# Hand-over from the level-1 phase to the levels-2/3 phase: store waits, start-up zeroing and its semaphores

A Trainium2 kernel in raw Bass, reviewed for correctness before it was run.

## The reference

~~~python
import numpy as np
import jax
import jax.numpy as jnp
def _softmax(x, axis=-1):
    return jax.nn.softmax(x, axis=axis)
def _gelu(x):
    return jax.nn.gelu(x, approximate=True)
def _silu(x):
    return jax.nn.silu(x)
def _sigmoid(x):
    return jax.nn.sigmoid(x)
def _layernorm(x, axis=-1, eps=1e-5):
    m = jnp.mean(x, axis=axis, keepdims=True)
    v = jnp.var(x, axis=axis, keepdims=True)
    return (x - m) / jnp.sqrt(v + eps)
def _scatter_add(tgt, idx, src, axis=0):
    return tgt.at[idx].add(src)
def _segment_sum(src, seg, n):
    return jax.ops.segment_sum(src, seg, n)
kernel_name = 'mk_conv_preact_d2_conv_nchw64_a99eca'
def setup_inputs(seed: int = 0):
    np.random.seed(seed)
    _w = jnp.asarray
    def _rec_inputs():
        import jax
        import jax.numpy as jnp
        _gk = jax.random.key(seed)
        x = 7.22e-05 + 1 * jax.random.normal(jax.random.fold_in(_gk, 1), (8, 64, 128, 128), jnp.float32)
        return x
    x = _rec_inputs()
    def _L0_conv_setup():
        import jax, jax.numpy as jnp
        import numpy as np
        ATT = 16
        SK = 3
        LK = 13
        LEVELS = 4
        B, C, H, W = (8, 64, 128, 128)
        OUT = 64
        def _conv(x, w, b=None, pad=0, dil=1):
            y = jax.lax.conv_general_dilated(x, w, (1, 1), [(pad, pad), (pad, pad)], rhs_dilation=(dil, dil), dimension_numbers=('NCHW', 'OIHW', 'NCHW'))
            return y if b is None else y + b[None, :, None, None]
        def _conv1x1(x, w, b):
            return jnp.einsum('oc,bchw->bohw', w, x) + b[None, :, None, None]
        def _conv_att2(x, kg_w1, kg_b1, kg_w2, kg_b2, lk_filter, fus_w, fus_b):
            b = x.shape[0]
            f_att, f_idt = (x[:, :ATT], x[:, ATT:])
            pooled = f_att.mean(axis=(2, 3))
            hdn = jax.nn.gelu(pooled @ kg_w1.T + kg_b1, approximate=False)
            ker = (hdn @ kg_w2.T + kg_b2).reshape(b, ATT, 1, SK, SK)
            def dyn(xi, ki):
                return jax.lax.conv_general_dilated(xi[None], ki, (1, 1), [(SK // 2, SK // 2)] * 2, dimension_numbers=('NCHW', 'OIHW', 'NCHW'), feature_group_count=ATT)[0]
            out_dk = jax.vmap(dyn)(f_att, ker)
            out_lk = _conv(f_att, lk_filter, pad=LK // 2)
            out = jnp.concatenate([out_lk + out_dk, f_idt], axis=1)
            return _conv1x1(out, fus_w, fus_b)
        def _msdam(x, ds_w3, ds_b3, ds_w1, ds_b1, kg_w1, kg_b1, kg_w2, kg_b2, lk_filter, fus_w, fus_b, fin_w, fin_b):
            att = lambda t: _conv_att2(t, kg_w1, kg_b1, kg_w2, kg_b2, lk_filter, fus_w, fus_b)
            feats = []
            for i in range(LEVELS):
                y = x
                if i > 0:
                    k = 2 ** i
                    bb, cc, hh, ww = y.shape
                    y = y.reshape(bb, cc, hh // k, k, ww // k, k).mean(axis=(3, 5))
                    d = 2 * (i + 1) + 1
                else:
                    d = 1
                y = jax.nn.relu(_conv(y, ds_w3[i], ds_b3[i], pad=d, dil=d))
                y = _conv1x1(y, ds_w1[i], ds_b1[i])
                feats.append(y)
            out = att(feats[0])
            for i in range(1, LEVELS):
                k = 2 ** i
                out = out + jnp.repeat(jnp.repeat(att(feats[i]), k, axis=2), k, axis=3)
            return _conv1x1(out, fin_w, fin_b)
        key = jax.random.key(seed)
        ks = jax.random.split(key, 8)
        def rn(k, shape, fan_in):
            return jax.random.normal(k, shape, jnp.float32) / np.float32(np.sqrt(fan_in))
        return {'x': jax.random.normal(ks[0], (B, C, H, W), jnp.float32), 'ds_w3': rn(ks[1], (LEVELS, C, C, 3, 3), C * 9), 'ds_b3': jnp.zeros((LEVELS, C), jnp.float32), 'ds_w1': rn(ks[2], (LEVELS, C, C), C), 'ds_b1': jnp.zeros((LEVELS, C), jnp.float32), 'kg_w1': rn(ks[3], (ATT // 2, ATT), ATT), 'kg_b1': jnp.zeros((ATT // 2,), jnp.float32), 'kg_w2': rn(ks[4], (ATT * SK * SK, ATT // 2), ATT // 2), 'kg_b2': jnp.zeros((ATT * SK * SK,), jnp.float32), 'lk_filter': rn(ks[5], (ATT, ATT, LK, LK), ATT * LK * LK), 'fus_w': rn(ks[6], (C, C), C), 'fus_b': jnp.zeros((C,), jnp.float32), 'fin_w': rn(ks[7], (OUT, C), C), 'fin_b': jnp.zeros((OUT,), jnp.float32)}
    _L0_conv_all = _L0_conv_setup()
    _L0_conv_in = {k: v for k, v in _L0_conv_all.items() if k in ('ds_w3', 'ds_b3', 'ds_w1', 'ds_b1', 'kg_w1', 'kg_b1', 'kg_w2', 'kg_b2', 'lk_filter', 'fus_w', 'fus_b', 'fin_w', 'fin_b', )}
    del _L0_conv_all
    def _L1_conv_setup():
        import jax, jax.numpy as jnp
        import numpy as np
        from jax import lax
        DN = ('NCHW', 'OIHW', 'NCHW')
        key = jax.random.key(seed)
        ks = jax.random.split(key, 7)
        B, IC, OC, H, W = (8, 64, 64, 128, 128)
        return {'x': jax.random.normal(ks[0], (B, IC, H, W), jnp.float32), 'w3': jax.random.normal(ks[1], (OC, IC, 3, 3), jnp.float32) * 0.05, 'b3': jax.random.normal(ks[2], (OC,), jnp.float32) * 0.05, 'w5': jax.random.normal(ks[3], (OC, IC, 5, 5), jnp.float32) * 0.05, 'b5': jax.random.normal(ks[4], (OC,), jnp.float32) * 0.05, 'wr': jax.random.normal(ks[5], (OC, 10, 1, 1), jnp.float32) * 0.1, 'br': jax.random.normal(ks[6], (OC,), jnp.float32) * 0.05}
    _L1_conv_all = _L1_conv_setup()
    _L1_conv_in = {k: v for k, v in _L1_conv_all.items() if k in ('w3', 'b3', 'w5', 'b5', 'wr', 'br', )}
    del _L1_conv_all
    return {
        "x": x,
        "L0_conv_ds_w3": _L0_conv_in["ds_w3"],
        "L0_conv_ds_b3": _L0_conv_in["ds_b3"],
        "L0_conv_ds_w1": _L0_conv_in["ds_w1"],
        "L0_conv_ds_b1": _L0_conv_in["ds_b1"],
        "L0_conv_kg_w1": _L0_conv_in["kg_w1"],
        "L0_conv_kg_b1": _L0_conv_in["kg_b1"],
        "L0_conv_kg_w2": _L0_conv_in["kg_w2"],
        "L0_conv_kg_b2": _L0_conv_in["kg_b2"],
        "L0_conv_lk_filter": _L0_conv_in["lk_filter"],
        "L0_conv_fus_w": _L0_conv_in["fus_w"],
        "L0_conv_fus_b": _L0_conv_in["fus_b"],
        "L0_conv_fin_w": _L0_conv_in["fin_w"],
        "L0_conv_fin_b": _L0_conv_in["fin_b"],
        "L1_conv_w3": _L1_conv_in["w3"],
        "L1_conv_b3": _L1_conv_in["b3"],
        "L1_conv_w5": _L1_conv_in["w5"],
        "L1_conv_b5": _L1_conv_in["b5"],
        "L1_conv_wr": _L1_conv_in["wr"],
        "L1_conv_br": _L1_conv_in["br"],
    }
def reference(x, L0_conv_ds_w3, L0_conv_ds_b3, L0_conv_ds_w1, L0_conv_ds_b1, L0_conv_kg_w1, L0_conv_kg_b1, L0_conv_kg_w2, L0_conv_kg_b2, L0_conv_lk_filter, L0_conv_fus_w, L0_conv_fus_b, L0_conv_fin_w, L0_conv_fin_b, L1_conv_w3, L1_conv_b3, L1_conv_w5, L1_conv_b5, L1_conv_wr, L1_conv_br):
    import jax
    import jax.numpy as jnp
    def _L0_conv_ref(x, ds_w3, ds_b3, ds_w1, ds_b1, kg_w1, kg_b1, kg_w2, kg_b2, lk_filter, fus_w, fus_b, fin_w, fin_b):
        import jax, jax.numpy as jnp
        import numpy as np
        ATT = 16
        SK = 3
        LK = 13
        LEVELS = 4
        B, C, H, W = (8, 64, 128, 128)
        OUT = 64
        def _conv(x, w, b=None, pad=0, dil=1):
            y = jax.lax.conv_general_dilated(x, w, (1, 1), [(pad, pad), (pad, pad)], rhs_dilation=(dil, dil), dimension_numbers=('NCHW', 'OIHW', 'NCHW'))
            return y if b is None else y + b[None, :, None, None]
        def _conv1x1(x, w, b):
            return jnp.einsum('oc,bchw->bohw', w, x) + b[None, :, None, None]
        def _conv_att2(x, kg_w1, kg_b1, kg_w2, kg_b2, lk_filter, fus_w, fus_b):
            b = x.shape[0]
            f_att, f_idt = (x[:, :ATT], x[:, ATT:])
            pooled = f_att.mean(axis=(2, 3))
            hdn = jax.nn.gelu(pooled @ kg_w1.T + kg_b1, approximate=False)
            ker = (hdn @ kg_w2.T + kg_b2).reshape(b, ATT, 1, SK, SK)
            def dyn(xi, ki):
                return jax.lax.conv_general_dilated(xi[None], ki, (1, 1), [(SK // 2, SK // 2)] * 2, dimension_numbers=('NCHW', 'OIHW', 'NCHW'), feature_group_count=ATT)[0]
            out_dk = jax.vmap(dyn)(f_att, ker)
            out_lk = _conv(f_att, lk_filter, pad=LK // 2)
            out = jnp.concatenate([out_lk + out_dk, f_idt], axis=1)
            return _conv1x1(out, fus_w, fus_b)
        def _msdam(x, ds_w3, ds_b3, ds_w1, ds_b1, kg_w1, kg_b1, kg_w2, kg_b2, lk_filter, fus_w, fus_b, fin_w, fin_b):
            att = lambda t: _conv_att2(t, kg_w1, kg_b1, kg_w2, kg_b2, lk_filter, fus_w, fus_b)
            feats = []
            for i in range(LEVELS):
                y = x
                if i > 0:
                    k = 2 ** i
                    bb, cc, hh, ww = y.shape
                    y = y.reshape(bb, cc, hh // k, k, ww // k, k).mean(axis=(3, 5))
                    d = 2 * (i + 1) + 1
                else:
                    d = 1
                y = jax.nn.relu(_conv(y, ds_w3[i], ds_b3[i], pad=d, dil=d))
                y = _conv1x1(y, ds_w1[i], ds_b1[i])
                feats.append(y)
            out = att(feats[0])
            for i in range(1, LEVELS):
                k = 2 ** i
                out = out + jnp.repeat(jnp.repeat(att(feats[i]), k, axis=2), k, axis=3)
            return _conv1x1(out, fin_w, fin_b)
        return _msdam(x, ds_w3, ds_b3, ds_w1, ds_b1, kg_w1, kg_b1, kg_w2, kg_b2, lk_filter, fus_w, fus_b, fin_w, fin_b)
    def _L1_conv_ref(x, w3, b3, w5, b5, wr, br):
        import jax, jax.numpy as jnp
        import numpy as np
        from jax import lax
        DN = ('NCHW', 'OIHW', 'NCHW')
        y3 = lax.conv_general_dilated(x, w3, (1, 1), 'SAME', dimension_numbers=DN) + b3[None, :, None, None]
        y5 = lax.conv_general_dilated(x, w5, (1, 1), 'SAME', dimension_numbers=DN) + b5[None, :, None, None]
        B, C, H, W = y3.shape
        P = jnp.pad(y3, ((0, 0), (0, 0), (1, 1), (1, 1)))
        shifts = [P[:, :, 2 - sw:2 - sw + H, 2 - sh:2 - sh + W] for sh in range(3) for sw in range(3)]
        stacked = jnp.stack([y5] + shifts, axis=2)
        out = jnp.einsum('bcghw,cg->bchw', stacked, wr[:, :, 0, 0]) + br[None, :, None, None]
        return out
    def _gn(v, G=32, eps=1e-5):
        B_, C_, H_, W_ = v.shape
        g = v.reshape(B_, G, C_ // G, H_, W_)
        m = jnp.mean(g, axis=(2, 3, 4), keepdims=True)
        s = jnp.var(g, axis=(2, 3, 4), keepdims=True)
        return ((g - m) / jnp.sqrt(s + eps)).reshape(v.shape)
    def _ln_c(v, eps=1e-6):
        m = jnp.mean(v, axis=1, keepdims=True)
        s = jnp.var(v, axis=1, keepdims=True)
        return (v - m) / jnp.sqrt(s + eps)
    def _ln_t(v, eps=1e-5):
        m = jnp.mean(v, axis=-1, keepdims=True)
        s = jnp.var(v, axis=-1, keepdims=True)
        return (v - m) / jnp.sqrt(s + eps)
    def _to_tokens(v):
        B_, C_, H_, W_ = v.shape
        return v.reshape(B_, C_, H_ * W_).transpose(0, 2, 1)
    def _from_tokens(t, like):
        B_, C_, H_, W_ = like.shape
        return t.transpose(0, 2, 1).reshape(B_, C_, H_, W_)
    x = x + _L0_conv_ref(_gn(x), L0_conv_ds_w3, L0_conv_ds_b3, L0_conv_ds_w1, L0_conv_ds_b1, L0_conv_kg_w1, L0_conv_kg_b1, L0_conv_kg_w2, L0_conv_kg_b2, L0_conv_lk_filter, L0_conv_fus_w, L0_conv_fus_b, L0_conv_fin_w, L0_conv_fin_b)
    x = x + _L1_conv_ref(_gn(x), L1_conv_w3, L1_conv_b3, L1_conv_w5, L1_conv_b5, L1_conv_wr, L1_conv_br)
    return x
_drawn_inputs = setup_inputs
def setup_inputs(seed=0):
    import zlib
    import numpy as np
    out = dict(_drawn_inputs(seed))
    spreads = {'L0_conv_ds_b3': (0.0, 0.1),
     'L0_conv_ds_b1': (0.0, 0.1),
     'L0_conv_kg_b1': (0.0, 0.1),
     'L0_conv_kg_b2': (0.0, 0.1),
     'L0_conv_fus_b': (0.0, 0.1),
     'L0_conv_fin_b': (0.0, 0.1)}
    factors = {'L1_conv_b3': 5.014, 'L1_conv_b5': 8.0}
    for name, (base, spread) in spreads.items():
        noise = np.random.default_rng([zlib.crc32(name.encode()), seed]).standard_normal(out[name].shape)
        drawn = base * np.exp(spread * noise) if base else spread * noise
        out[name] = jnp.asarray(drawn.astype(out[name].dtype))
    for name, factor in factors.items():
        out[name] = (out[name] * factor).astype(out[name].dtype)
    return out
~~~

## The kernel before

This version passed the check below.

Parts that the change does not touch are left out, as marked.

~~~python
from contextlib import ExitStack
import numpy as np
import concourse.bass as bass
from concourse import mybir
F32 = mybir.dt.float32
F32R = mybir.dt.float32r
ALU = mybir.AluOpType
ACT = mybir.ActivationFunctionType
AX = mybir.AxisListType
P = 128
B, C, H, W = 8, 64, 128, 128
ATT = 16
NI = C - ATT
LK = 13
LEVELS = 4
EPS = 1e-5
NPAIR = H // 2
NPB, NCB = 7, 4
DYN = [(pb, cb) for pb in (2, 3, 4) for cb in (1, 2)]
ND = len(DYN)
NSTAT = NPB * NCB - ND
SIDE = {1: 64, 2: 32, 3: 16}
DIL = {1: 5, 2: 7, 3: 9}
# ... lines 24 to 27 left out
PIX = [(dr, dc) for dr in range(2) for dc in range(4)]
# ... lines 29 to 41 left out
def conv_kernel(nc, x, w3t, w1t, w1, b3, b1, kgw1t, kgb1, kgw2, kgb2, lkt, fus, fusb, fint, finb,
                c3t, c5t, c3b, c5b, wr, wrt, br, tapmask, chmask, slotmask, groupavg, out):
    zs = nc.dram_tensor("z_level1", (B, C, NPAIR, W // 2), F32)
    zs2 = nc.dram_tensor("z_levels23", (B, C, H // 4, W // 4), F32)
    xs = nc.dram_tensor("x_layer1", (B, P, NPAIR, W), F32)
    es = nc.dram_tensor("edges", (B, P, 256), F32)
    fs = nc.dram_tensor("features", (B, P, 4, NPAIR, 9), F32)
    cs = nc.dram_tensor("conv5_weights", (P, 15 * P), F32)
    with ExitStack() as ctx:
        def sb(name, shape, dt=F32, stack=ctx):
            return stack.enter_context(nc.sbuf_tensor(name, shape, dt))
        spent = []
        def sem(name, stack=ctx):
            handle = nc.alloc_semaphore(name)
# ... lines 56 to 61 left out
        def psum(name, shape):
            return ctx.enter_context(nc.psum_tensor(name, shape, F32))
# ... lines 64 to 142 left out
        DSTEPS = 6
# ... lines 144 to 157 left out
        GSTEPS = 6
# ... lines 159 to 207 left out
        plen = {lv: SIDE[lv] + DIL[lv] + (SIDE[lv] + DIL[lv]) % 2 for lv in SIDE}
        p2 = sb("p2", [P, B, half[2], SIDE[2]], stack=st1)
        w3h = sb("w3h", [P, 3, 9, P], F32R, stack=st1)
        w3l = sb("w3l", [P, 3, 9, P], F32R, stack=st1)
# ... lines 212 to 224 left out
        with ExitStack() as st:
            def s1(name):
                return sem("p1_" + name, st)
            D1, S1, N1 = DIL[1], SIDE[1], half[1]
            NB1, NQ1 = N1 // 2, S1 // 4
            LEN1 = prow[1] * plen[1] + 2 * D1
            xc = sb("xc", [P, 2, 8, W], stack=st)
            pl1 = sb("pl1", [P, prow[1], S1], stack=st)
            nh = sb("nh1", [P, LEN1], F32R, stack=st)
            nl = sb("nl1", [P, LEN1], F32R, stack=st)
            rf = sb("rf1", [P, 2, 512], stack=st)
            rh = sb("rh1", [P, N1, S1 + 8], F32R, stack=st)
            rl = sb("rl1", [P, N1, S1 + 8], F32R, stack=st)
            fh = sb("fh1", [P, N1 + 6, NQ1 + 4], F32R, stack=st)
            fl = sb("fl1", [P, N1 + 6, NQ1 + 4], F32R, stack=st)
# ... lines 240 to 271 left out
            l1_z, l1_ld, l1_lw = s1("l1_z"), s1("l1_ld"), s1("l1_lw")
            t5_d, t5_st = s1("t5_d"), s1("t5_st")
            steps = Steps(s1("l1_s"), 200)
            def g(sh, sw):
# ... lines 276 to 291 left out
            NLD, NLATE = 16 * len(loads), 16 * len(late)
# ... lines 293 to 301 left out
            NA_G = 3 + 3 * 8
            NA_N, NA_P = 7, 13
            NX = 8
            NCH = S1 // 16
            QF, QL, QY = 3, 5, 6
            Q = QY + 4
# ... lines 308 to 331 left out
            l_l = s1("l_l")
            zst = s1("zst")
            ps_lk = ps_edge
            def nview(a, r0, r1):
                return a[:, D1:D1 + prow[1] * plen[1]].rearrange("p (r c) -> p r c", c=plen[1])[:, r0:r1, 0:S1]
            def prep_at(k, last):
                return [] if last else [(0, 1), (2, 3), (4,), ()][k]
            with nc.Block() as block:
                @block.sync
                def _(sp):
# ... lines 342 to 346 left out
                    sp.sem_inc(l_l, 1)
                    sp.sem_inc(zst, 16)
                    def prep(i):
                        with sp.Fori(0, NX // 2) as t:
# ... lines 351 to 359 left out
                        sp.dma_start(pl1[0:C, D1 + N1:N1 + 2 * D1, :], pl1[C:P, D1:2 * D1, :]).then_inc(halo, 16)
                        sp.dma_start(pl1[C:P, 0:D1, :], pl1[0:C, N1:D1 + N1, :]).then_inc(halo, 16)
                    def store(i):
                        sp.wait_ge(qfree, 2 + Q * (i + 1))
                        alone(sp)
                        for r in range(2):
                            sp.dma_start(zs.ap()[i, :, N1 * r:N1 * r + N1, :],
                                         z1[r * C:r * C + C, :, :]).then_inc(zst, 16)
                    prep(0)
                    with sp.Fori(0, B - 1) as i:
                        prep(i + 1)
                        store(i)
                    store(B - 1)
                    sp.wait_ge(t5_d, 1)
                    sp.dma_start(cs.ap(), tile5.rearrange("p a b c -> p (a b c)")).then_inc(t5_st, 16)
                    sp.wait_ge(t5_st, 16)
                    sp.wait_ge(zst, 16 + 32 * B)
                @block.gpsimd
                def _(pool):
                    def filter_low(dr, dc):
                        q = slot(dr, dc) * ATT
                        pool.tensor_tensor(lk_l[:, :, :, q:q + ATT], lk_part(dr, dc),
                                           lk_h[:, :, :, q:q + ATT].bitcast(F32), ALU.subtract).then_inc(s_lo, 1)
                    def prep_chunk(i, c):
                        pool.wait_ge(xc_full[c % 2], 32 * (NX // 2 * i + c // 2 + 1))
                        v = xc[:, c % 2, :, :].rearrange("p (r a) (c b) -> p r a c b", a=2, b=2)
                        quad_sum(pool, pl1[:, D1 + 4 * c:D1 + 4 * c + 4, :], lambda a, b: v[:, :, a, :, b], p_acc,
                                 i * (2 * NX + 2) + 2 * c).then_inc(pl_done, 1)
                    def prep_rest(i):
                        pool.wait_ge(pl_done, 2 + NX * (i + 1))
                        v = pl1[:, D1:D1 + N1, :].rearrange("p (r a) (c b) -> p r a c b", a=2, b=2)
                        quad_sum(pool, p2[:, bass.ds(i, 1), :, :].rearrange("p i r c -> p (i r) c"),
                                 lambda a, b: v[:, :, a, :, b], p_acc, i * (2 * NX + 2) + 2 * NX).then_inc(p2_done, 1)
                    def norm(i):
                        for k, (r0, r1) in enumerate(pieces):
                            pool.wait_ge(n_h, NCH * i + k + 1)
                            pool.tensor_tensor(nview(nl, r0, r1), pl1[:, r0:r1, :], nview(nh, r0, r1).bitcast(F32),
                                               ALU.subtract).then_inc(n_l, 1)
                    def body(i, last, first=False):
                        pool.wait_ge(n_l, NCH * (i + 1))
                        alone(pool)
                        for k in range(NCH):
                            pool.wait_ge(r_h, NCH * i + k + 1)
                            r = slice(8 * k, 8 * k + 8)
                            pool.tensor_tensor(rl[:, r, 2:2 + S1],
                                               rf[:, k % 2, :].rearrange("p (r c) -> p r c", c=S1),
                                               rh[:, r, 2:2 + S1].bitcast(F32), ALU.subtract).then_inc(r_l, 1)
                            for c in prep_at(k, last):
                                prep_chunk(i + 1, c)
# ... lines 409 to 414 left out
                        if not last:
                            for c in range(NX - 3, NX):
                                prep_chunk(i + 1, c)
                            prep_rest(i + 1)
                            norm(i + 1)
                    pool.memset(lks, 0.0).then_inc(s_zero, 1)
                    pool.memset(idt, 0.0).then_inc(s_zero, 1)
                    pool.memset(zeros[:, :], 0.0).then_inc(a_p, 1)
                    for t in (nh, nl):
                        pool.memset(t[:, 0:D1].bitcast(F32), 0.0).then_inc(a_p, 1)
                        pool.memset(t[:, D1:D1 + prow[1] * plen[1]].bitcast(F32).rearrange(
                            "p (r c) -> p r c", c=plen[1])[:, :, S1:plen[1]], 0.0).then_inc(a_p, 1)
                        pool.memset(t[:, LEN1 - D1:LEN1].bitcast(F32), 0.0).then_inc(a_p, 1)
                    for c in range(NX):
                        prep_chunk(0, c)
                    prep_rest(0)
                    norm(0)
                    for t in (rh, rl):
                        pool.memset(t[:, :, 0:2].bitcast(F32), 0.0).then_inc(a_p, 1)
                        pool.memset(t[:, :, 2 + S1:8 + S1].bitcast(F32), 0.0).then_inc(a_p, 1)
# ... lines 435 to 442 left out
                def _(act):
                    def norm(i, k):
                        r0, r1 = pieces[k]
                        act.wait_ge(n_f, NCH * i + k + 1)
# ... lines 447 to 454 left out
                    def body(i, last, first=False):
# ... lines 456 to 493 left out
                        if not last:
                            for k in range(NCH):
                                norm(i + 1, k)
                    def load_w3(k):
                        for r in range(2):
# ... lines 499 to 518 left out
                    for k in range(NCH):
                        norm(0, k)
                    act.wait_ge(a_s, 2)
                    load_w3(1)
# ... lines 523 to 529 left out
                def _(dve):
# ... lines 531 to 535 left out
                    def prep_rest(i):
# ... lines 537 to 552 left out
                        dve.wait_ge(p2_done, i + 1)
                    def norm(i, k):
                        r0, r1 = pieces[k]
                        dve.tensor_scalar(pl1[:, r0:r1, :], pl1[:, r0:r1, :], coef[:, 0:1], coef[:, 1:2],
# ... lines 557 to 665 left out
                    def body(i, last, first=False):
# ... lines 667 to 704 left out
                        sums.done(dve.tensor_reduce(rsum[:, 0:1], rs[:, :], AX.X, ALU.add))
                        dve.wait_ge(zst, 16 + 32 * i)
                        for k in range(3):
                            plain(i, k)
# ... lines 709 to 742 left out
                        if not last:
                            norm(i + 1, 0)
                            norm(i + 1, 1)
                        for p in range(4):
                            dve.wait_ge(qful, Q * i + QY + p + 1)
# ... lines 748 to 753 left out
                            if p < 2 and not last:
                                norm(i + 1, 2 + p)
                        if last:
                            edge_bias()
# ... lines 758 to 778 left out
                    for k in range(NCH):
                        norm(0, k)
                    dve.wait_ge(s_late, NLATE)
                    body(0, False, True)
# ... lines 783 to 786 left out
                def _(pe):
                    def plain(i, k):
# ... lines 789 to 792 left out
                        product(pe, ps_q[:, u % 2, :].rearrange("p (r c) -> p r c", c=S1), idt_h[:, 0, :],
                                idt_l[:, 0, :], rh[v], rl[v], True, True).then_inc(qful, 1)
                    def body(i, last, first=False):
                        for k in range(NCH):
                            pe.wait_ge(n_l, NCH * i + k + 1)
                            pe.wait_ge(mfree, NCH * i + k + 1)
                            for t in range(9):
                                o0 = (8 * k + (t // 3) * D1) * plen[1] + (t % 3) * D1
                                vh, vl = (a[:, o0:o0 + 8 * plen[1]].rearrange("p (r c) -> p r c", c=plen[1])
                                          [:, :, 0:S1] for a in (nh, nl))
                                mm = product(pe, ps_main[:, k % 2, :].rearrange("p (r c) -> p r c", c=S1),
# ... lines 804 to 816 left out
                        for j, (dr, dc) in enumerate(PIX):
                            a = 112 - ATT * slot(dr, dc)
                            for hf in range(2):
                                v = (slice(hf * C, hf * C + C), slice(dr, None, 2), slice(dc, dc + 4 * NQ1 + 5, 4))
                                w = (v[0], 0, slice(a, a + P))
                                mm = product(pe, ps_q[:, 1 - hf, 0:NB1 * (NQ1 + 2)].rearrange("p (n q) -> p n q", q=NQ1 + 2),
                                             fa_h[w], fa_l[w], rh[v], rl[v], j == 0, j == 7)
                                if j == 7:
                                    mm.then_inc(qful, 1)
# ... lines 826 to 863 left out
                        mm = pe.matmul(ps_q[:, 1, 0:1], fin_s, fusb_s, start=False, stop=(lv == LEVELS - 1))
                    mm.then_inc(s_mm, 1)
                    group_mean_pe(pe, stats, 0, avg)
                    group_var_pe(pe, stats, 0, avg)
                    pe.wait_ge(a_s, 2)
                    pe.wait_ge(a_p, NA_N)
                    body(0, False, True)
                    with pe.Fori(1, B - 1) as i:
                        body(i, False)
                    body(B - 1, True)
        G = 2
        NG = B // G
        with ExitStack() as st:
            def s1(name):
                return sem("pb_" + name, st)
            order = (3, 2)
            NB = {lv: half[lv] // 2 for lv in order}
            NQ = {lv: SIDE[lv] // 4 for lv in order}
            LEN = {lv: prow[lv] * plen[lv] + 2 * DIL[lv] for lv in order}
            pl = {lv: sb(f"pl{lv}", [P, G, prow[lv], SIDE[lv]], stack=st) for lv in order}
            nh = {lv: sb(f"nh{lv}", [P, G, LEN[lv]], F32R, stack=st) for lv in order}
            nl = {lv: sb(f"nl{lv}", [P, G, LEN[lv]], F32R, stack=st) for lv in order}
            rh = {lv: sb(f"rh{lv}", [P, G, half[lv], SIDE[lv] + 8], F32R, stack=st) for lv in order}
            rl = {lv: sb(f"rl{lv}", [P, G, half[lv], SIDE[lv] + 8], F32R, stack=st) for lv in order}
            TOP = {2: 0, 3: half[2] + 3}
            NJ = TOP[3] + half[3]
            fjh = sb("fjh", [P, G, NJ + 6, NQ[2] + 4], F32R, stack=st)
            fjl = sb("fjl", [P, G, NJ + 6, NQ[2] + 4], F32R, stack=st)
            fh = {lv: fjh[:, :, TOP[lv]:TOP[lv] + half[lv] + 6, 0:NQ[lv] + 4] for lv in order}
            fl = {lv: fjl[:, :, TOP[lv]:TOP[lv] + half[lv] + 6, 0:NQ[lv] + 4] for lv in order}
            z = {lv: sb(f"z{lv}", [P, 2, G, half[lv], SIDE[lv]], stack=st) for lv in order}
            KB = {lv: NB[lv] * NQ[lv] for lv in order}
            AT = {2: 0, 3: KB[2]}
            KJ = KB[2] + KB[3]
# ... lines 898 to 902 left out
            flat = stat[:, :, :].rearrange("p a b -> p (a b)")
            coefs = flat[:, 0:4 * B].rearrange("p (l k b) -> p l k b", l=2, k=2)
            cg = flat[:, 4 * B:4 * B + 4 * G].rearrange("p (l k b) -> p l k b", l=2, k=2)
            items = [(lv, j) for lv in order for j in range(G)]
            NI1 = len(items)
            convs = [(3, None, ps_stat[:, 0:G * half[3] * SIDE[3]])] + [(2, j, ps_main[:, j, :]) for j in range(G)]
            relus = [(0, slice(j * 128, j * 128 + 128)) for j in range(G)] + [(1 - j, slice(0, 512)) for j in range(G)]
            rf_used = (0, 0, 0, G)
            QI, QY = 4, 4 + NI1
            Q = QY + 8
            ps_j = ps_edge[:, 0:G * NJ * NQ[2]].rearrange("p (g n q) -> p g n q", g=G, q=NQ[2])
            ps_lk = {lv: ps_j[:, :, TOP[lv]:TOP[lv] + half[lv], 0:NQ[lv]] for lv in order}
            made = [0, 1, NI1 - 1, G]
            cf_s = s1("cf")
            p_acc = s1("p_acc")
            zero = s1("zero")
            nzero = s1("nzero")
            cg_s = s1("cg_s")
            s3 = s1("s3")
            n_i = s1("n_i")
            halo = {lv: s1(f"halo{lv}") for lv in order}
            n_h, n_l = s1("n_h"), s1("n_l")
            main = s1("main")
            mfree = s1("mfree")
            r_h = s1("r_h")
            r_l = s1("r_l")
            qful, qfree = s1("qful"), s1("qfree")
            f_h, f_z = s1("f_h"), s1("f_z")
            pooled_s, chain, hdn_s, ker_s = s1("pooled"), s1("chain"), s1("hdn"), s1("ker")
            dyn = Steps(s1("dyn"), NI1 * DSTEPS)
            z_up = s1("z_up")
# ... lines 934 to 936 left out
            l_l = s1("l_l")
            zst = s1("zst")
            def nview(a, lv):
                d, n, m = DIL[lv], prow[lv], plen[lv]
                return a[lv][:, :, d:d + n * m].rearrange("p g (r c) -> p g r c", c=m)[:, :, :, 0:SIDE[lv]]
            def tiles_of(k):
                if k == NI1 - 1:
                    return lk_mid(lk_h), lk_mid(lk_l)
                return (t[:, k % G, :, :].rearrange("p (b c) m -> p b (c m)", b=3) for t in (dt_h, dt_l))
            with nc.Block() as block:
                @block.sync
                def _(sp):
# ... lines 949 to 951 left out
                    sp.sem_inc(l_l, 2)
                    sp.sem_inc(zst, 16)
                    sp.sem_inc(z_up, 1)
                    def halos(g):
                        for k, lv in enumerate(order):
                            sp.wait_ge(n_i, NI1 * g + G * (k + 1))
                            alone(sp)
                            d, n2 = DIL[lv], half[lv]
                            m = min(d, n2)
                            for j in range(G):
                                sp.dma_start(pl[lv][0:C, j, d + n2:d + n2 + m, :],
                                             pl[lv][C:P, j, d:d + m, :]).then_inc(halo[lv], 16)
                                sp.dma_start(pl[lv][C:P, j, d - m:d, :],
                                             pl[lv][0:C, j, d + n2 - m:d + n2, :]).then_inc(halo[lv], 16)
                    def store(g):
                        sp.wait_ge(z_up, 1 + 2 * G * (g + 1))
                        alone(sp)
                        for j in range(G):
                            for r in range(2):
                                sp.dma_start(zs2.ap()[G * g + j, :, half[2] * r:half[2] * r + half[2], :],
                                             z[2][r * C:r * C + C, g % 2, j, :, :]).then_inc(zst, 16)
                    sp.wait_ge(zero, 2)
                    halos(0)
                    for g in range(NG):
                        if g:
                            store(g - 1)
                        if g + 1 < NG:
                            halos(g + 1)
                    store(NG - 1)
                    sp.wait_ge(zst, 16 + 32 * G * NG)
                @block.gpsimd
                def _(pool):
                    def sums3(g):
                        v = p2[:, bass.ds(G * g, G), :, :].rearrange("p g (r a) (c b) -> p g r a c b", a=2, b=2)
                        quad_sum(pool, pl[3][:, :, DIL[3]:DIL[3] + half[3], :], lambda a, b: v[:, :, :, a, :, b],
                                 p_acc, 2 * g).then_inc(s3, 1)
                    def norm(g):
                        for k, lv in enumerate(order):
                            pool.wait_ge(n_h, 2 * g + k + 1)
                            for j in range(G):
                                pool.tensor_tensor(nview(nl, lv)[:, j], pl[lv][:, j, :, :],
                                                   nview(nh, lv)[:, j].bitcast(F32), ALU.subtract).then_inc(n_l, 1)
                    def body(g, last):
                        for k, (lv, j) in enumerate(items):
                            pool.wait_ge(r_h, NI1 * g + k + 1)
                            s, (b, c) = SIDE[lv], relus[k]
                            pool.tensor_tensor(rl[lv][:, j, :, 2:2 + s],
                                               rf[:, b, c].rearrange("p (r c) -> p r c", c=s),
                                               rh[lv][:, j, :, 2:2 + s].bitcast(F32), ALU.subtract).then_inc(r_l, 1)
                        if not last:
                            pool.wait_ge(n_l, NI1 * (g + 1))
                            alone(pool)
                            sums3(g + 1)
                        pool.wait_ge(qfree, 2 + Q * g + 4)
                        alone(pool)
                        for lv in order:
                            n, q = half[lv], NQ[lv]
                            for t in (fh[lv], fl[lv]):
                                for j in range(G):
                                    pool.memset(t[0:C, j, 3:3 + n, 1:2].bitcast(F32), 0.0).then_inc(f_z, 1)
                                    pool.memset(t[C:P, j, 3:3 + n, 1 + q:2 + q].bitcast(F32), 0.0).then_inc(f_z, 1)
                        pool.wait_ge(f_z, 8 * G * (g + 1))
                        alone(pool)
                        if not last:
                            norm(g + 1)
                    for lv in order:
                        pool.memset(pl[lv][:, :, :, :], 0.0).then_inc(zero, 1)
                    pool.wait_ge(zero, 2)
                    sums3(0)
                    for t in (rh[3], rl[3], rh[2], rl[2], fjh, fjl):
                        pool.memset(t[:, :, :, :].bitcast(F32), 0.0).then_inc(zero, 1)
                    pool.wait_ge(zero, 8)
                    norm(0)
                    for g in range(NG):
                        body(g, g == NG - 1)
                @block.scalar
                def _(act):
                    def norm(g):
                        for k, lv in enumerate(order):
                            act.wait_ge(halo[lv], 32 * G * (g + 1))
                            for j in range(G):
                                ins = act.activation(nview(nh, lv)[:, j], pl[lv][:, j, :, :], ACT.Identity)
                            ins.then_inc(n_h, 1)
                    def relu(g, k):
                        lv, j = items[k]
                        act.wait_ge(main, 3 * g + (1 if lv == 3 else 2 + j))
                        act.wait_ge(r_l, 2 * G + NI1 * g + rf_used[k])
                        b, c = relus[k]
# ... lines 1040 to 1052 left out
                        act.wait_ge(lk_f, g + 1)
                        for lv in order:
                            for hf in range(2):
                                act.activation(lh[:, hf, :, AT[lv]:AT[lv] + KB[lv]].rearrange(
                                    "p g (n q) -> p g n q", q=NQ[lv]), ps_lk[lv][:, :, NB[lv] * hf:NB[lv] * (hf + 1), :],
                                    ACT.Identity).then_inc(l_h, 1)
                    def body(g, prev):
                        if g is not None:
                            for k in range(NI1 - 1):
                                relu(g, k)
                        if prev is not None:
                            filtered(prev)
                        if g is None:
                            return
                        relu(g, NI1 - 1)
                        features(g, 0)
                        chain_act(act, g, NI1, chain, hdn_s)
                        features(g, 1)
                        if g + 1 < NG:
                            norm(g + 1)
                    act.wait_ge(nzero, 4)
                    norm(0)
                    for g in range(NG):
                        body(g, g - 1 if g else None)
                    body(None, NG - 1)
                @block.vector
                def _(dve):
                    def norm(g):
                        dve.tensor_copy(cg[:, :, :, :].rearrange("p l k b -> p (l k) b"),
                                        coefs[:, :, :, :].rearrange("p l k b -> p (l k) b")[:, :, bass.ds(G * g, G)]
                                        ).then_inc(cg_s, 1)
                        dve.wait_ge(cg_s, g + 1)
                        dve.wait_ge(s3, g + 1)
                        for k, lv in enumerate(order):
                            for j in range(G):
                                dst = pl[lv][:, j, DIL[lv]:DIL[lv] + half[lv], :]
                                src = dst if lv == 3 else p2[:, bass.ds(G * g + j, 1), :, :].rearrange(
                                    "p g r c -> p (g r) c")
                                dve.tensor_scalar(dst, src, cg[:, k, 0, j:j + 1], cg[:, k, 1, j:j + 1], ALU.subtract,
                                                  ALU.mult).then_inc(n_i, 1)
                    def r_high(g, k):
                        lv, j = items[k]
                        dve.wait_ge(mfree, 2 * G + NI1 * g + k + 1)
                        s, (b, c) = SIDE[lv], relus[k]
                        dve.tensor_copy(rh[lv][:, j, :, 2:2 + s],
                                        rf[:, b, c].rearrange("p (r c) -> p r c", c=s)).then_inc(r_h, 1)
                    def features(g, k):
# ... lines 1100 to 1111 left out
                    def plain(g, k):
                        lv, j = items[k]
                        dve.wait_ge(qful, Q * g + QI + k + 1)
                        dve.tensor_copy(z[lv][:, g % 2, j, :, :].rearrange("p a b -> p (a b)"),
                                        ps_q[:, k % 2, 0:half[lv] * SIDE[lv]]).then_inc(qfree, 1)
                    def filtered(g):
                        dve.wait_ge(l_h, 4 * g + 4)
# ... lines 1119 to 1135 left out
                    def upsample(g):
                        dve.wait_ge(qfree, 2 + Q * (g + 1))
                        for r in range(2):
                            for j in range(G):
                                v = z[2][:, g % 2, j, r::2, :].rearrange("p a (b c) -> p a b c", c=2)
                                zz = z[3][:, g % 2, j, :, :].unsqueeze(3).to_broadcast([P, half[3], SIDE[3], 2])
                                dve.tensor_tensor(v, v, zz, ALU.add).then_inc(z_up, 1)
                    def body(g, prev):
# ... lines 1144 to 1158 left out
                        if g + 1 < NG:
                            dve.wait_ge(n_l, NI1 * (g + 1))
                            norm(g + 1)
                        chain_taps_dve(dve, g, NI1, chain, ker_s)
                        features(g, 1)
                        if g > 1:
                            dve.wait_ge(zst, 16 + 32 * G * (g - 1))
                        for k in range(NI1):
                            plain(g, k)
                        dve.wait_ge(ker_s, g + 1)
                        dyn.start(g)
                        for k in made:
                            if k == G:
                                dve.wait_ge(dt_f, g + 1)
                            dynamic_tiles(dve, dyn, kerr[:, k, :], *tiles_of(k))
                            dyn.wait(dve)
                    for k, lv in enumerate(order):
                        k2 = float((H // SIDE[lv]) ** 2)
                        dve.tensor_scalar(coefs[:, k, 0, :], gn0[:, :, 0], k2, None, ALU.mult).then_inc(cf_s, 1)
                        dve.tensor_scalar(coefs[:, k, 1, :], gn0[:, :, 1], 1.0 / k2, None, ALU.mult).then_inc(cf_s, 1)
                    for lv in order:
                        for t in (nh[lv], nl[lv]):
                            dve.memset(t[:, :, :].bitcast(F32), 0.0).then_inc(nzero, 1)
                    dve.wait_ge(cf_s, 4)
                    norm(0)
                    for g in range(NG):
                        body(g, g - 1 if g else None)
                    body(None, NG - 1)
                @block.tensor
                def _(pe):
                    still = [(pb, cb) for pb in range(NPB) for cb in range(NCB) if (pb, cb) not in DYN]
                    def fixed_taps(g):
                        pe.wait_ge(l_l, 2 + 4 * g)
                        for m, (pb, cb) in enumerate(still):
                            v = (slice(None), slice(None), slice(pb, pb + NJ), slice(cb, cb + NQ[2]))
                            product(pe, ps_j, lk_h[:, pb, cb, :], lk_l[:, pb, cb, :], fjh[v], fjl[v], m == 0, False)
                    def dynamic_taps(g, at, ms):
                        k = made[at]
                        lv, j = items[k]
                        n, q = half[lv], NQ[lv]
# ... lines 1199 to 1213 left out
                    def conv(g, k, t):
                        lv, j, o = convs[k]
                        s, d, n = SIDE[lv], DIL[lv], half[lv]
                        if t == 0:
                            pe.wait_ge(n_l, NI1 * g + (G if lv == 3 else NI1))
# ... lines 1219 to 1221 left out
                        sel = slice(None) if lv == 3 else j
                        o0 = (t // 3) * d * plen[lv] + (t % 3) * d
                        vh, vl = (a[lv][:, :, o0:o0 + n * plen[lv]].rearrange(
                            "p g (r c) -> p g r c", c=plen[lv])[:, sel, :, 0:s] for a in (nh, nl))
                        mm = product(pe, o, w3h[:, lv - 1, t, :], w3l[:, lv - 1, t, :], vh, vl, t == 0, t == 8)
                        if t == 8:
                            mm.then_inc(main, 1)
                    def attention(g, p):
                        dr, dc = PIX[p]
                        if p == 0:
                            pe.wait_ge(l_l, 2 + 4 * (g + 1))
                        pe.wait_ge(qfree, Q * g + QY + p + 1)
                        for hf in range(2):
                            w = slice(slot(dr, dc) * P + C * (1 - hf), slot(dr, dc) * P + C * (1 - hf) + P)
                            mm = product(pe, ps_q[:, p % 2, 0:G * KJ], ga_h[:, w], ga_l[:, w],
                                         lh[:, hf, :, :].rearrange("p g k -> p (g k)"),
                                         ll[:, hf, :, :].rearrange("p g k -> p (g k)"), hf == 0, hf == 1)
                        mm.then_inc(qful, 1)
                    def pointwise(g, k):
                        lv = order[k]
                        pe.wait_ge(r_l, 2 * G + NI1 * g + (G if k == 0 else NI1))
                        pe.wait_ge(qfree, Q * g + 2 * k + 2)
                        n, q = NB[lv], NQ[lv] + 2
                        for m, (dr, dc) in enumerate(PIX):
                            a = 112 - ATT * slot(dr, dc)
                            for hf in range(2):
                                v = (slice(hf * C, hf * C + C), slice(None), slice(dr, None, 2),
                                     slice(dc, dc + 4 * q - 3, 4))
                                w = (v[0], lv - 1, slice(a, a + P))
                                mm = product(pe, ps_q[:, hf, 0:G * n * q].rearrange("p (g n q) -> p g n q", g=G, q=q),
                                             fa_h[w], fa_l[w], rh[lv][v], rl[lv][v], m == 0, m == 7)
                                if m == 7:
                                    mm.then_inc(qful, 1)
                            if k == 0 and m == 3:
                                chain_hidden(pe, g, NI1, 2, pooled_s, chain)
                    def plain(g, k):
                        lv, j = items[k]
                        pe.wait_ge(qfree, Q * g + QI + k + 1)
                        v = (slice(None), j, slice(None), slice(2, 2 + SIDE[lv]))
                        o = ps_q[:, k % 2, 0:half[lv] * SIDE[lv]].rearrange("p (r c) -> p r c", c=SIDE[lv])
                        product(pe, o, idt_h[:, lv - 1, :], idt_l[:, lv - 1, :], rh[lv][v], rl[lv][v], True,
                                True).then_inc(qful, 1)
                    def body(g, prev):
# ... lines 1265 to 1297 left out
        NT = NPAIR // 8
        NS = 4
        with ExitStack() as st:
# ... lines 1301 to 1317 left out
            rf = sb("rf0", [P, 8, W], stack=st)
            rh = sb("rh0", [P, 2, 8, W + 8], F32R, stack=st)
            rl = sb("rl0", [P, 2, 8, W + 8], F32R, stack=st)
            rp_h = sb("rp_h", [P, 2, 4, 8, 36], F32R, stack=st)
            rp_l = sb("rp_l", [P, 2, 2, 8, 36], F32R, stack=st)
# ... lines 1323 to 1345 left out
            with nc.Block() as block:
# ... lines 1347 to 1614 left out
                def _(pe):
# ... lines 1616 to 1631 left out
                    def pointwise(i, t):
                        n, s = NT * i + t, t % 2
                        pe.wait_ge(r_l, 1 + n + 1)
                        for h in range(2):
                            pe.wait_ge(x_o, 2 * n + h + 1)
                            v = (slice(None), s, slice(4 * h, 4 * h + 4), slice(2, 2 + W))
                            product(pe, ps_all[:, 6 + h, :].rearrange("p (a b) -> p a b", b=W), idt0_h[:, :],
                                    idt0_l[:, :], rh[v], rl[v], True, True).then_inc(q_x, 1)
                        pe.wait_ge(f_w, n + 1)
                        pe.wait_ge(r_h, 2 * n + 2)
# ... lines 1642 to 1663 left out
        QN = NPAIR * 8
        with ExitStack() as st:
# ... lines 1666 to 1696 left out
            NBS, NBG = 12, 11
# ... lines 1698 to 1716 left out
            NQB = 4
# ... lines 1718 to 2196 left out
        GR = 4
        NV = NPAIR // (4 * GR)
        NG1 = B * NV
        NK = 6
        ORDER = (1, 2, 3, 4, 0, 5)
        U_READY = {1: 3, 2: 5, 3: 8, 4: 10, 0: 11, 5: 12}
        with ExitStack() as st:
# ... lines 2204 to 2234 left out
            YN = (2, 3, 4, 6)
            NOS = 26
            OS = (0, 7, 13, 19)
# ... lines 2238 to 2241 left out
            with nc.Block() as block:
# ... lines 2243 to 2293 left out
                def _(act):
                    def norm(i, v):
                        act.wait_ge(xf[v], 16 * (i + 1))
                        act.wait_ge(v_f, 10 + 5 * (NV * i + v - 1))
# ... lines 2298 to 2557 left out
def kernel(x, L0_conv_ds_w3, L0_conv_ds_b3, L0_conv_ds_w1, L0_conv_ds_b1, L0_conv_kg_w1, L0_conv_kg_b1,
# ... lines 2559 to 2582 left out
    for name, v in arrays.items():
        v = np.ascontiguousarray(v)
        feeds["in_" + name] = v
        aps[name] = nc.dram_tensor("in_" + name, v.shape, mybir.dt.from_np(v.dtype), kind="ExternalInput").ap()
    out = nc.dram_tensor("out_0", (B, C, H, W), F32, kind="ExternalOutput").ap()
# ... lines 2588 to 2591 left out
~~~

## The change

The change shortens the seam between the level-1 phase and the phase that handles levels 3 and 2. The sync engine no longer sits out the last `z1` stores and the `cs` store before the block ends; it waits for them in the next block, just before its first halo DMA. Start-up zeroing is cut to the bytes that need it: only the pad strips of `nh`, `nl`, `rh` and `rl`. It is also split so that VectorE clears `pl[2]` while GpSimd clears `pl[3]`, and the clears not needed at once move behind the first `norm(0)`. New semaphores `zero2` and `zero3` and the counts `NZ` and 12 tie the readers to these clears.

~~~diff
--- before.py
+++ after.py
@@ -371,10 +371,8 @@
                         store(i)
                     store(B - 1)
                     sp.wait_ge(t5_d, 1)
                     sp.dma_start(cs.ap(), tile5.rearrange("p a b c -> p (a b c)")).then_inc(t5_st, 16)
-                    sp.wait_ge(t5_st, 16)
-                    sp.wait_ge(zst, 16 + 32 * B)
                 @block.gpsimd
                 def _(pool):
                     def filter_low(dr, dc):
                         q = slot(dr, dc) * ATT
@@ -875,8 +873,9 @@
         NG = B // G
         with ExitStack() as st:
             def s1(name):
                 return sem("pb_" + name, st)
+            z1_stored = zst
             order = (3, 2)
             NB = {lv: half[lv] // 2 for lv in order}
             NQ = {lv: SIDE[lv] // 4 for lv in order}
             LEN = {lv: prow[lv] * plen[lv] + 2 * DIL[lv] for lv in order}
@@ -914,9 +913,10 @@
             ps_lk = {lv: ps_j[:, :, TOP[lv]:TOP[lv] + half[lv], 0:NQ[lv]] for lv in order}
             made = [0, 1, NI1 - 1, G]
             cf_s = s1("cf")
             p_acc = s1("p_acc")
-            zero = s1("zero")
+            zero, zero2, zero3 = s1("zero"), s1("zero2"), s1("zero3")
+            NZ = 10
             nzero = s1("nzero")
             cg_s = s1("cg_s")
             s3 = s1("s3")
             n_i = s1("n_i")
@@ -969,9 +969,12 @@
                         for j in range(G):
                             for r in range(2):
                                 sp.dma_start(zs2.ap()[G * g + j, :, half[2] * r:half[2] * r + half[2], :],
                                              z[2][r * C:r * C + C, g % 2, j, :, :]).then_inc(zst, 16)
-                    sp.wait_ge(zero, 2)
+                    sp.wait_ge(t5_st, 16)
+                    sp.wait_ge(z1_stored, 16 + 32 * B)
+                    sp.wait_ge(zero3, 1)
+                    sp.wait_ge(zero2, 1)
                     halos(0)
                     for g in range(NG):
                         if g:
                             store(g - 1)
@@ -1013,16 +1016,19 @@
                         pool.wait_ge(f_z, 8 * G * (g + 1))
                         alone(pool)
                         if not last:
                             norm(g + 1)
+                    pool.memset(pl[3][:, :, :, :], 0.0).then_inc(zero3, 1)
+                    pool.wait_ge(zero3, 1)
+                    sums3(0)
+                    norm(0)
                     for lv in order:
-                        pool.memset(pl[lv][:, :, :, :], 0.0).then_inc(zero, 1)
-                    pool.wait_ge(zero, 2)
-                    sums3(0)
-                    for t in (rh[3], rl[3], rh[2], rl[2], fjh, fjl):
+                        for t in (rh[lv], rl[lv]):
+                            pool.memset(t[:, :, :, 0:2].bitcast(F32), 0.0).then_inc(zero, 1)
+                            pool.memset(t[:, :, :, 2 + SIDE[lv]:8 + SIDE[lv]].bitcast(F32), 0.0).then_inc(zero, 1)
+                    for t in (fjh, fjl):
                         pool.memset(t[:, :, :, :].bitcast(F32), 0.0).then_inc(zero, 1)
-                    pool.wait_ge(zero, 8)
-                    norm(0)
+                    pool.wait_ge(zero, NZ)
                     for g in range(NG):
                         body(g, g == NG - 1)
                 @block.scalar
                 def _(act):
@@ -1064,14 +1070,15 @@
                             filtered(prev)
                         if g is None:
                             return
                         relu(g, NI1 - 1)
+                        act.wait_ge(zero, NZ)
                         features(g, 0)
                         chain_act(act, g, NI1, chain, hdn_s)
                         features(g, 1)
                         if g + 1 < NG:
                             norm(g + 1)
-                    act.wait_ge(nzero, 4)
+                    act.wait_ge(nzero, 12)
                     norm(0)
                     for g in range(NG):
                         body(g, g - 1 if g else None)
                     body(None, NG - 1)
@@ -1175,12 +1182,18 @@
                     for k, lv in enumerate(order):
                         k2 = float((H // SIDE[lv]) ** 2)
                         dve.tensor_scalar(coefs[:, k, 0, :], gn0[:, :, 0], k2, None, ALU.mult).then_inc(cf_s, 1)
                         dve.tensor_scalar(coefs[:, k, 1, :], gn0[:, :, 1], 1.0 / k2, None, ALU.mult).then_inc(cf_s, 1)
+                    dve.memset(pl[2][:, :, :, :], 0.0).then_inc(zero2, 1)
                     for lv in order:
+                        d, n = DIL[lv], prow[lv] * plen[lv]
                         for t in (nh[lv], nl[lv]):
-                            dve.memset(t[:, :, :].bitcast(F32), 0.0).then_inc(nzero, 1)
+                            dve.memset(t[:, :, 0:d].bitcast(F32), 0.0).then_inc(nzero, 1)
+                            dve.memset(t[:, :, d:d + n].bitcast(F32).rearrange("p g (r c) -> p g r c", c=plen[lv])
+                                       [:, :, :, SIDE[lv]:plen[lv]], 0.0).then_inc(nzero, 1)
+                            dve.memset(t[:, :, d + n:d + n + d].bitcast(F32), 0.0).then_inc(nzero, 1)
                     dve.wait_ge(cf_s, 4)
+                    dve.wait_ge(zero2, 1)
                     norm(0)
                     for g in range(NG):
                         body(g, g - 1 if g else None)
                     body(None, NG - 1)
@@ -1239,8 +1252,9 @@
                         mm.then_inc(qful, 1)
                     def pointwise(g, k):
                         lv = order[k]
                         pe.wait_ge(r_l, 2 * G + NI1 * g + (G if k == 0 else NI1))
+                        pe.wait_ge(zero, NZ)
                         pe.wait_ge(qfree, Q * g + 2 * k + 2)
                         n, q = NB[lv], NQ[lv] + 2
                         for m, (dr, dc) in enumerate(PIX):
                             a = 112 - ATT * slot(dr, dc)
~~~

## The check

The check is the build for the chip, then a run in the instruction-level simulator with its race detector on. The run must end, and the outputs must be finite and agree with the reference within bounds. The ways it can end:

A. it passes
B. a data race: two accesses to the same memory (SBUF, PSUM or DRAM) that nothing orders, a PSUM bank conflict among them
C. a semaphore race: a wait that different increments can meet, or an increment or clear that is not ordered with a wait and can change what the wait sees
D. deadlock or hang: instructions wait on each other for ever, whether the build finds the cycle, the simulator stops, or the run times out
E. NaN or inf turns up in an output or on the way
F. wrong values: finite, but they differ from the reference by more than the check allows
G. a read of memory that was never written or still holds another tile's data, or an access out of bounds
H. the build refuses the kernel: no space, an operand or instruction that the hardware rules do not allow, or a check of the builder such as low-precision accumulation
I. the chip stops the program with an error

## The review, before the run

**Stores still in flight when their SBUF is handed on (highest risk).** The last `store(B - 1)` and the `cs` store may still be reading `z1` and `tile5` after the phase-1 stack closes. The Trainium skill's DMA page says only the full completion count shows that data has landed, and SP now waits for that count later. What matters is which bytes phase two writes before SP passes `sp.wait_ge(z1_stored, 16 + 32 * B)`.

- Both stacks open at the same level, so they should share a base address.
- Phase 1, bytes per partition: `xc` 8192, `pl1` 10752, `nh1` and `nl1` 11800 each, `rf1` 4096, `rh1` and `rl1` 9216 each, `fh1` and `fl1` 3040 each. The sum is 71152. If `z1` and `tile5` are tensors of their own, they come after that or live in an outer stack.
- Phase two: `pl` 3328+7680, `nh` 5552+9712, and `nl` the same. The early clears end at 41536.
- `rh`, `rl`, `fjh` and `fjl` reach 61184. Their clears now follow Pool's `norm(0)`, which waits on `n_h`, then `halo`, then SP's waits.
- `z[2]` ends at 71424. It, `rf`, `lh` and `ll` are written only after the first convolution, behind the same chain.
- The early `coefs` and `cg` writes go to a flattened `stat`, which looks like an outer tensor.

The early writes therefore miss the stores. The exception would be `tile5` being a view of `xc`, `pl1`, `nh1` or `nl1`, and its definition is not shown.

**Semaphores crossing the stack.** `z1_stored = zst` is taken before `zst` is rebound, and `t5_st` is not rebound. The final value 16 + 2·16·8 = 272 is the full total. If closing the stack cleared these handles, the new waits would race or hang. The `spent` list suggests deferred clearing, and no clear call stands between the two phases. The body of `sem` is hidden.

**Counts.**
- `zero`: 2 levels × 2 tensors × 2 strips + 2 = 10 = `NZ`.
- `nzero`: 2 × 2 × 3 = 12.
- `zero2` and `zero3` get one increment each. No wait relies on a partial count.

**Deadlock.** Pool clears `pl[3]` and runs `sums3(0)`, raising `s3`. DVE `norm(0)` raises `n_i`, SP halos raise `halo`, ACT raises `n_h`, and Pool `norm(0)` follows. The strip clears come next and raise `zero`, which releases PE `pointwise` and ACT `features`. PE `conv` needs `n_l`. There is no cycle.

**Coverage of the pads.**
- `nh`/`nl`: head `0:d`, row tails `SIDE:plen`, tail `d+n:d+n+d`, and LEN = n + 2d. The row tails are 10 and 8 wide for dilations 9 and 7. ACT and Pool write all `prow` rows of the interior. The largest tap offset plus its rows ends exactly at LEN.
- `rh`/`rl`: columns 0–1 and S+2 to S+7 are cleared, and `2:2+s` is written. `pointwise` reads up to column 3+4(NQ+1) = S+7. `plain` reads only the interior.

**Ordering of readers.**
- PE reads the `nh` pads after `n_l`, whose chain passes ACT's `nzero` wait.
- PE reads the `rh` pads after `pe.wait_ge(zero, NZ)`.
- ACT waits `zero` before writing features. DVE's features should be ordered by `qful` from `pointwise`.
- Pool waits `zero` before `body`, so its `f_z` clears follow the full clears of `fjh` and `fjl`.
- `r_high` on DVE may overlap Pool's strip clears, but the bytes are disjoint. Phase 1 clears its `rh` strips the same way.
- `pl[2]`: DVE waits `zero2` before `norm`, and SP waits it before the halos. `pl[3]`: Pool waits `zero3` before `sums3`, DVE gets it through `s3`, and SP waits it directly.

**Shapes and numerics.** The strided clears have a partition dim and three free dims, as `upsample` already uses. The values are the same zeros, and arithmetic is untouched.

Least trust: where `tile5` lives, then what `sem` does when its stack closes.

A 0.70, B 0.13, C 0.06, D 0.04, E 0.01, F 0.02, G 0.02, H 0.01, I 0.01

Forecast: A.

## The result

The version passed the check. It also gave the right result on a Trainium2 chip.

## Which parts matter

Each of these was run through the same check:

- the change without its part at lines 973 to 973 (from `sp.wait_ge(zero, 2)`) of the kernel before: deadlocked ("DeadlockException: Deadlock detected! / simulate(): machine quiescent with 32 timeline(s) still parked — deadlock: /   core 0 I-2694: parked on SemWait { wait: SyncWait { sync_type: semaphore, id: 154, ant_name: Some("pb_zero"), wait_mode: sem_ge_imm, wait_value: Some(2), wait_reg: None }, receive_overhead_ns: 0 }")
- the change without its part at lines 1017 to 1068 (from `for lv in order:`) of the kernel before: failed with a data race ("RaceCondition: Single-core race (core 0) / WRITE(pl2) without proper synchronization with prior op WRITE(pl2) which is Pool instruction #310, but this WRITE is only synchronized with Pool instructions through #308. / Prior Instruction I-2772 :  PL Memset out=[dt.float32@pl2_set:[[1920, 128], [1, 1920]]] mode=Const constant=0  update:S[pb_zero]++1")
- the change without its part at lines 1179 to 1243 (from `for lv in order:`) of the kernel before: deadlocked ("DeadlockException: Deadlock detected! / simulate(): machine quiescent with 28 timeline(s) still parked — deadlock: /   core 0 I-2697: parked on SemWait { wait: SyncWait { sync_type: semaphore, id: 155, ant_name: Some("pb_zero2"), wait_mode: sem_ge_imm, wait_value: Some(1), wait_reg: None }, receive_overhead_ns: 0 }")

## Why

The hand-over holds because, by the review's sizes, the early phase-two writes miss the stores, and because the sync engine still waits for the phase-1 stores before its first halo DMA, which the later writes (`z[2]`, `rf`, `lh` and `ll` among them) follow. Each group of clears that was moved also has its own semaphore.

**Stores in flight across the seam.** The waits for `t5_st` and `zst` left the end of the level-1 block and now precede `halos(0)`. The target is the full total: a seed of 16 plus 8 trips of two stores at 16 each, or 272. The clears of `rh`, `rl`, `fjh` and `fjl` come after Pool's `norm(0)`. That runs through `n_h`, ACT's wait on `halo`, and SP's `sp.wait_ge(z1_stored, 16 + 32 * B)`.

In the printed code, the SBUF writes that can run before SP passes are those into `pl`, the `nh`/`nl` pads, `coefs` and `cg`. By the review's sizes, the first two groups end at byte 41536. The Pool memset in the second run agrees with the size used for `pl[2]` (1920 elements, 7680 bytes). The race detector passed the whole version, so it reported no race there. Where `z1`, `tile5` and `stat` live is not in the printed code.

**The alias.** `z1_stored = zst` stands before `zst = s1("zst")`. Phase two's own `zst` also reaches 272, but only through stores that come later on SP. Naming `zst` in the new wait would have parked SP ahead of its own stores (not run).

**Order of the clears.** SP's wait is at the head, before `halos(0)`. Pool's `zero` increments now come after its `norm(0)`, which waits on `n_h`. ACT raises `n_h` only after `halo`, and SP raises `halo` only after its head wait.

With `sp.wait_ge(zero, 2)` kept, SP waited for Pool and Pool, through ACT, waited for SP. The first run parked on `pb_zero` at 2 accordingly. Giving `pl[3]` and `pl[2]` the separate semaphores `zero3` and `zero2` breaks that cycle.

**One writer for `pl[2]`.** DVE now clears it, and waits `zero2` before `norm(0)` writes its interior. With Pool's old loop kept, Pool cleared it too. The second run reported an unordered WRITE(pl2) after a Pool memset that raises `pb_zero`. The message does not name the later write; DVE's own memset fits.

**The DVE half.** Without it nothing raises `zero2`, and SP parked there in the third run. That version would also leave `nzero` at 4 against ACT's wait for 12. The printed line shows only the first of these.

**Counts and pads.** `nzero` gets 2 × 2 × 3 = 12, and `zero` gets 8 + 2 = 10 = `NZ`. The row tails are 26 − 16 = 10 and 40 − 32 = 8 columns wide; ACT writes the rest of each row in `nh` and Pool in `nl`. A missed strip that a tap reads would have left old or unwritten bytes for the matmuls (not run).

**Readers of the late clears.** Pool waits `zero` for `NZ` before `body`, so its `r_l` increments follow all ten clears. PE's first `pointwise` needs such increments, if `r_l` starts at exactly 2·G. ACT's last `relu` needs them too. The two added `zero` waits then look redundant, but no run removed them alone.

**Not settled.** No run took out the `z1_stored` or `t5_st` wait by itself. The first run dropped them but deadlocked for another reason.

## On a chip

The version gave the right result on a Trainium2 chip, but a right result does not measure the timing margin at the seam. The Trainium skill's page "DMA: Bandwidth & Descriptors" says that only the full count of a DMA semaphore means all the data has landed, and the code waits for the full 272 and 16; the simulator pass alone would not show how late real stores land.

## The review in hindsight

The forecast was right. The deciding step was to ask which phase-two writes can happen before SP passes its moved waits. The review then followed the late clears back through `n_h` and `halo` to SP. The same walk, run forward from Pool's `pl[3]` clear, showed there was no cycle, and the first run confirms how tight that order is.

The counts of 10, 12 and 272 hold against the code. The remaining doubt was placed on `tile5` and on `sem`, whose definitions are not printed in full, and that was fair.

One small gap: the review lists `pe.wait_ge(zero, NZ)` as what orders PE's pad reads. It does not notice that the path through Pool's `r_l` probably orders them already.

## What to carry to other kernels

When a completion wait moves from the end of one phase into the next, list every write the next phase can make before that wait. Compare those bytes with the sources and the destinations of the transfers still in flight, and any early reads with their destinations. When start-up clears move behind other work, check that each wait still names a semaphore raised by the clears it needs, and that those clears do not themselves wait for the waiter: the runs here show a deadlock where a wait stayed on the old semaphore, and another where the new semaphore had no producer. When a clear moves to another engine, check that the old engine no longer makes it, since the run that kept both clears of `pl[2]` failed with a data race on it.
